# Computing the gathered table row numbers along one partition and spreading them over partitions with a matmul

A Trainium2 kernel in raw Bass, reviewed for correctness before it was run.

## The reference

~~~python
import numpy as np
import jax
import jax.numpy as jnp
def _softmax(x, axis=-1):
    return jax.nn.softmax(x, axis=axis)
def _gelu(x):
    return jax.nn.gelu(x, approximate=True)
def _silu(x):
    return jax.nn.silu(x)
def _sigmoid(x):
    return jax.nn.sigmoid(x)
def _layernorm(x, axis=-1, eps=1e-05):
    m = jnp.mean(x, axis=axis, keepdims=True)
    v = jnp.var(x, axis=axis, keepdims=True)
    return (x - m) / jnp.sqrt(v + eps)
def _scatter_add(tgt, idx, src, axis=0):
    return tgt.at[idx].add(src)
def _segment_sum(src, seg, n):
    return jax.ops.segment_sum(src, seg, n)
kernel_name = 'mk_cond_resid_d1_seqx_r4_102d6b'
def setup_inputs(seed: int=0):
    np.random.seed(seed)
    _w = jnp.asarray
    def _rec_inputs():
        import jax
        import jax.numpy as jnp
        _rk = jax.random.key(seed)
        x = -7.109e-05 + 0.9999 * jax.random.normal(jax.random.fold_in(_rk, 1), (64, 64, 512), jnp.float32)
        _lenS = 64 - jax.random.randint(jax.random.fold_in(_rk, 7), (64,), 0, max(1, 64 // 4) + 1, jnp.int32)
        _lenS2 = 64 - jax.random.randint(jax.random.fold_in(_rk, 8), (64,), 0, max(1, 64 // 4) + 1, jnp.int32)
        itok_B_1_198 = jax.random.randint(jax.random.fold_in(_rk, 11), (64,), 1, 199, jnp.int32)
        return (x, itok_B_1_198)
    x, itok_B_1_198 = _rec_inputs()
    def _L0_cond_setup():
        import jax, jax.numpy as jnp
        import numpy as np
        B, C, T = (128, 64, 512)
        S, D = (200, 64)
        key = jax.random.key(seed)
        k1, k2, k3 = jax.random.split(key, 3)
        x = jax.random.normal(k1, (B, C, T), dtype=jnp.float32)
        conditions = jax.random.randint(k2, (B,), 0, S, dtype=jnp.int64)
        weights = jax.random.normal(k3, (S, C, D), dtype=jnp.float32) / jnp.sqrt(jnp.float32(C))
        return {'x': x, 'conditions': conditions, 'weights': weights}
    _L0_cond_all = _L0_cond_setup()
    _L0_cond_in = {k: v for k, v in _L0_cond_all.items() if k in ('weights',)}
    del _L0_cond_all
    return {'x': x, 'itok_B_1_198': itok_B_1_198, 'L0_cond_weights': _L0_cond_in['weights']}
def reference(x, itok_B_1_198, L0_cond_weights):
    import jax
    import jax.numpy as jnp
    def _L0_cond_ref(x, conditions, weights):
        import jax, jax.numpy as jnp
        import numpy as np
        B, C, T = (128, 64, 512)
        S, D = (200, 64)
        w = weights[conditions]
        return jnp.einsum('bct,bcd->bdt', x, w)
    x = x + _L0_cond_ref(x, itok_B_1_198, L0_cond_weights)
    return x
_drawn_inputs = setup_inputs
def setup_inputs(seed=0):
    import zlib
    import numpy as np
    out = dict(_drawn_inputs(seed))
    spreads = {}
    factors = {}
    for name, (base, spread) in spreads.items():
        noise = np.random.default_rng([zlib.crc32(name.encode()), seed]).standard_normal(out[name].shape)
        drawn = base * np.exp(spread * noise) if base else spread * noise
        out[name] = jnp.asarray(drawn.astype(out[name].dtype))
    for name, factor in factors.items():
        out[name] = (out[name] * factor).astype(out[name].dtype)
    return out
~~~

## The kernel before

This version passed the check below.

~~~python
import concourse.bass as bass
from concourse import mybir
from contextlib import ExitStack
PAIR = 2
def conditioned_residual_kernel(nc: bass.Bass, x: bass.AP, conditions: bass.AP, table: bass.AP, out: bass.AP):
    fp32 = mybir.dt.float32
    i32 = mybir.dt.int32
    ALU = mybir.AluOpType
    P, PAIRS, T = x.shape
    C = D = P // PAIR
    LINE = conditions.shape[2]
    Q = 32
    K = C // Q
    TURNS = PAIRS // 4
    SETS = 2
    TILED = TURNS // 2
    ctx = ExitStack()
    with ctx:
        def sbuf(name, shape, dtype):
            return ctx.enter_context(nc.sbuf_tensor(name, shape, dtype))
        def semaphore(name):
            return ctx.enter_context(nc.semaphore(name))
        x_sb = sbuf("x_sb", [P, PAIRS, T], fp32)
        y_sb = sbuf("y_sb", [P, PAIRS, T], fp32)
        condition_of = sbuf("condition_of", [P, LINE], i32)
        piece = sbuf("piece", [P, K], fp32)
        table_row = sbuf("table_row", [P, 1], i32)
        gathered = sbuf("gathered", [P, D * Q], fp32)
        w_all = sbuf("w_all", [P, D, PAIRS], fp32)
        w_diag = sbuf("w_diag", [P, PAIRS - 4 * TILED, PAIR * D], fp32)
        product = [[ctx.enter_context(nc.psum_tensor(f"product{s}_{h}", [P, 2, T], fp32)) for h in range(PAIR)]
                   for s in range(SETS)]
        x_loaded = [semaphore(f"x_loaded{turn}") for turn in range(TURNS)]
        condition_loaded = semaphore("condition_loaded")
        pieces_set = semaphore("pieces_set")
        rows_known = semaphore("rows_known")
        w_gathered = semaphore("w_gathered")
        identity_added = semaphore("identity_added")
        w_ready = semaphore("w_ready")
        w_zeroed = semaphore("w_zeroed")
        w_placed = semaphore("w_placed")
        multiplied = semaphore("multiplied")
        moved_by_act = semaphore("moved_by_act")
        moved_by_dve = semaphore("moved_by_dve")
        stored = semaphore("stored")
        block = ctx.enter_context(nc.Block())
        def halves(h):
            return slice(h * C, (h + 1) * C)
        def pairs_of(turn):
            return slice(4 * turn, 4 * turn + 4)
        @block.sync
        def _(sp):
            for turn in range(TURNS):
                sp.dma_start(x_sb[:, pairs_of(turn), :], x[:, pairs_of(turn), :]).then_inc(x_loaded[turn], 16)
            for turn in range(TURNS):
                sp.wait_ge(moved_by_act, turn + 1)
                sp.wait_ge(moved_by_dve, turn + 1)
                sp.dma_start(out[:, pairs_of(turn), :], y_sb[:, pairs_of(turn), :]).then_inc(stored, 16)
            sp.wait_ge(stored, 16 * TURNS)
        @block.scalar
        def _(act):
            for h in range(PAIR):
                act.dma_start(condition_of[halves(h), :],
                              bass.AP(conditions.tensor, h * Q * LINE, [[0, K], [LINE, Q], [1, LINE]])
                              ).then_inc(condition_loaded, 16)
            for turn in range(TURNS):
                if turn < TILED:
                    later = slice(4 * turn, 4 * turn + 4)
                    act.wait_ge(w_ready, 1)
                    for h in range(PAIR):
                        nc.scalar.copy(w_diag[halves(h), later, h * D:(h + 1) * D],
                                       w_all[halves(h), :, pairs_of(TILED + turn)].rearrange("p d n -> p n d")
                                       ).then_inc(w_placed, 1)
                act.wait_ge(multiplied, turn + 1)
                nc.scalar.copy(y_sb[:, 4 * turn:4 * turn + 2, :], product[turn % SETS][0][:, :, :]
                               ).then_inc(moved_by_act, 1)
        @block.gpsimd
        def _(pool):
            for q in range(P // Q):
                nc.gpsimd.memset(piece[q * Q:(q + 1) * Q, 0:1], float(1 - q % K)).then_inc(pieces_set, 1)
            pool.wait_ge(pieces_set, 2 * (P // Q))
            nc.gpsimd.memset(w_diag[halves(1), :, 0:D], 0.0).then_inc(w_zeroed, 1)
            pool.wait_ge(rows_known, 1)
            nc.gpsimd.indirect_dma_start(gathered[:, :], None, table,
                                         bass.IndirectOffsetOnAxis(ap=table_row[:, 0:1], axis=0)
                                         ).then_inc(w_gathered, 16)
        @block.tensor
        def _(pe):
            pe.wait_ge(w_ready, 1)
            for turn in range(TURNS):
                pe.wait_ge(x_loaded[turn], 16)
                if turn >= SETS:
                    pe.wait_ge(moved_by_act, turn - SETS + 1)
                    pe.wait_ge(moved_by_dve, turn - SETS + 1)
                if turn == TILED:
                    pe.wait_ge(w_zeroed, 2)
                if turn >= TILED:
                    pe.wait_ge(w_placed, PAIR * (turn - TILED + 1))
                for j in range(2):
                    for g in range(2):
                        n = 4 * turn + 2 * j + g
                        if turn >= TILED:
                            product_of = nc.tensor.matmul(product[turn % SETS][j][:, g, :], w_diag[:, n - 4 * TILED, :],
                                                          x_sb[:, n, :], start=True, stop=True)
                            continue
                        for h in range(PAIR):
                            product_of = nc.tensor.matmul(product[turn % SETS][h][halves(g), j, :],
                                                          w_all[halves(h), :, n], x_sb[halves(h), n, :],
                                                          start=True, stop=True)
                product_of.then_inc(multiplied, 1)
        @block.vector
        def _(dve):
            for q in range(P // Q):
                nc.vector.memset(piece[q * Q:(q + 1) * Q, 1:2], float(q % K)).then_inc(pieces_set, 1)
            nc.vector.memset(w_diag[halves(0), :, D:PAIR * D], 0.0).then_inc(w_zeroed, 1)
            dve.wait_ge(condition_loaded, 16 * PAIR)
            dve.wait_ge(pieces_set, 2 * (P // Q))
            nc.vector.tensor_scalar(table_row[:, :], condition_of[:, 0:1], float(K), piece[:, 1:2],
                                    ALU.mult, ALU.add).then_inc(rows_known, 1)
            dve.wait_ge(w_gathered, 16)
            diagonal = bass.AP(gathered, 0, [[D * Q, P], [Q + 1, Q], [Q * Q, K]])
            nc.vector.tensor_tensor(diagonal, diagonal, piece[:, :].unsqueeze(1).to_broadcast([P, Q, K]), ALU.add
                                    ).then_inc(identity_added, 1)
            dve.wait_ge(identity_added, 1)
            nc.vector.transpose(w_all[:, :, :], gathered[:, :].rearrange("p (d c) -> p d c", d=D)
                                ).then_inc(w_ready, 1)
            for turn in range(TURNS):
                dve.wait_ge(multiplied, turn + 1)
                nc.vector.tensor_copy(y_sb[:, 4 * turn + 2:4 * turn + 4, :], product[turn % SETS][1][:, :, :]
                                      ).then_inc(moved_by_dve, 1)
def kernel(x, itok_B_1_198, L0_cond_weights):
    import numpy as np
    import concourse.bacc as bacc
    from concourse.bass_utils import run_bass_kernel_spmd
    nc = bacc.Bacc("TRN2", target_bir_lowering=False, num_devices=1)
    B, C, T = x.shape
    S, _, D = L0_cond_weights.shape
    Q = 32
    LINE = 16
    x_laid = np.asarray(x).reshape(B // PAIR, PAIR, C, T).transpose(1, 2, 0, 3).reshape(PAIR * C, B // PAIR, T)
    table = np.asarray(L0_cond_weights).reshape(S, C // Q, Q, D).transpose(0, 1, 3, 2).reshape(S * (C // Q), D * Q)
    conditions = np.zeros((PAIR, B // PAIR, LINE), np.int32)
    conditions[:, :, 0] = np.asarray(itok_B_1_198).reshape(B // PAIR, PAIR).T
    arrays = {"x": np.ascontiguousarray(x_laid),
              "conditions": conditions,
              "weights": np.ascontiguousarray(table)}
    args = [nc.dram_tensor(name, a.shape, mybir.dt.from_np(a.dtype), kind="ExternalInput").ap()
            for name, a in arrays.items()]
    out = nc.dram_tensor("out", x_laid.shape, mybir.dt.float32, kind="ExternalOutput").ap()
    conditioned_residual_kernel(nc, *args, out)
    result = run_bass_kernel_spmd(nc, [arrays], core_ids=[0])
    laid = np.asarray(result.results[0]["out"])
    tiled = laid[:, :B // 4].reshape(2, D, B // 16, PAIR, 2, T).transpose(2, 4, 0, 3, 1, 5).reshape(B // 2, D, T)
    whole = laid[:, B // 4:].reshape(PAIR, D, B // 4, T).transpose(2, 0, 1, 3).reshape(B // 2, D, T)
    return np.concatenate([tiled, whole])
~~~

## The change

The kernel used to load the condition indices with two replicating DMAs, one padded line per partition, and compute the table row on every partition. This version loads the 64 indices once, as a compact line on one partition. VectorE forms `K * condition + k` along that line. A one-row fp32 matmul against a single 1.0 spreads the 128 row numbers over 128 partitions in PSUM, and a VectorE copy casts them to int32 for the indirect gather. The aim is a shorter index path before the weight gather, with the rest of the kernel unchanged.

~~~diff
--- before.py
+++ after.py
@@ -7,9 +7,8 @@
     i32 = mybir.dt.int32
     ALU = mybir.AluOpType
     P, PAIRS, T = x.shape
     C = D = P // PAIR
-    LINE = conditions.shape[2]
     Q = 32
     K = C // Q
     TURNS = PAIRS // 4
     SETS = 2
@@ -21,9 +20,12 @@
         def semaphore(name):
             return ctx.enter_context(nc.semaphore(name))
         x_sb = sbuf("x_sb", [P, PAIRS, T], fp32)
         y_sb = sbuf("y_sb", [P, PAIRS, T], fp32)
-        condition_of = sbuf("condition_of", [P, LINE], i32)
+        condition = sbuf("condition", [1, PAIR, Q], i32)
+        piece_along = sbuf("piece_along", [1, PAIR, K, Q], fp32)
+        row_along = sbuf("row_along", [1, PAIR, K, Q], fp32)
+        one = sbuf("one", [1, 1], fp32)
         piece = sbuf("piece", [P, K], fp32)
         table_row = sbuf("table_row", [P, 1], i32)
         gathered = sbuf("gathered", [P, D * Q], fp32)
         w_all = sbuf("w_all", [P, D, PAIRS], fp32)
@@ -31,8 +33,11 @@
         product = [[ctx.enter_context(nc.psum_tensor(f"product{s}_{h}", [P, 2, T], fp32)) for h in range(PAIR)]
                    for s in range(SETS)]
         x_loaded = [semaphore(f"x_loaded{turn}") for turn in range(TURNS)]
         condition_loaded = semaphore("condition_loaded")
+        along_set = semaphore("along_set")
+        rows_along = semaphore("rows_along")
+        rows_spread = semaphore("rows_spread")
         pieces_set = semaphore("pieces_set")
         rows_known = semaphore("rows_known")
         w_gathered = semaphore("w_gathered")
         identity_added = semaphore("identity_added")
@@ -58,12 +63,9 @@
                 sp.dma_start(out[:, pairs_of(turn), :], y_sb[:, pairs_of(turn), :]).then_inc(stored, 16)
             sp.wait_ge(stored, 16 * TURNS)
         @block.scalar
         def _(act):
-            for h in range(PAIR):
-                act.dma_start(condition_of[halves(h), :],
-                              bass.AP(conditions.tensor, h * Q * LINE, [[0, K], [LINE, Q], [1, LINE]])
-                              ).then_inc(condition_loaded, 16)
+            act.dma_start(condition[:, :, :], conditions).then_inc(condition_loaded, 16)
             for turn in range(TURNS):
                 if turn < TILED:
                     later = slice(4 * turn, 4 * turn + 4)
                     act.wait_ge(w_ready, 1)
@@ -85,8 +87,11 @@
                                          bass.IndirectOffsetOnAxis(ap=table_row[:, 0:1], axis=0)
                                          ).then_inc(w_gathered, 16)
         @block.tensor
         def _(pe):
+            pe.wait_ge(rows_along, 1)
+            nc.tensor.matmul(product[0][0][:, 0, 0:1], row_along[:, :, :, :].rearrange("one h k n -> one (h k n)"),
+                             one[:, :], start=True, stop=True).then_inc(rows_spread, 1)
             pe.wait_ge(w_ready, 1)
             for turn in range(TURNS):
                 pe.wait_ge(x_loaded[turn], 16)
                 if turn >= SETS:
@@ -109,15 +114,20 @@
                                                           start=True, stop=True)
                 product_of.then_inc(multiplied, 1)
         @block.vector
         def _(dve):
+            for k in range(K):
+                nc.vector.memset(piece_along[:, :, k, :], float(k)).then_inc(along_set, 1)
+            nc.vector.memset(one[:, :], 1.0).then_inc(along_set, 1)
             for q in range(P // Q):
                 nc.vector.memset(piece[q * Q:(q + 1) * Q, 1:2], float(q % K)).then_inc(pieces_set, 1)
             nc.vector.memset(w_diag[halves(0), :, D:PAIR * D], 0.0).then_inc(w_zeroed, 1)
-            dve.wait_ge(condition_loaded, 16 * PAIR)
-            dve.wait_ge(pieces_set, 2 * (P // Q))
-            nc.vector.tensor_scalar(table_row[:, :], condition_of[:, 0:1], float(K), piece[:, 1:2],
-                                    ALU.mult, ALU.add).then_inc(rows_known, 1)
+            dve.wait_ge(along_set, K + 1)
+            dve.wait_ge(condition_loaded, 16)
+            nc.vector.scalar_tensor_tensor(row_along[:, :, :, :], condition[:, :, :].unsqueeze(2).to_broadcast([1, PAIR, K, Q]),
+                                           float(K), piece_along[:, :, :, :], ALU.mult, ALU.add).then_inc(rows_along, 1)
+            dve.wait_ge(rows_spread, 1)
+            nc.vector.tensor_copy(table_row[:, :], product[0][0][:, 0, 0:1]).then_inc(rows_known, 1)
             dve.wait_ge(w_gathered, 16)
             diagonal = bass.AP(gathered, 0, [[D * Q, P], [Q + 1, Q], [Q * Q, K]])
             nc.vector.tensor_tensor(diagonal, diagonal, piece[:, :].unsqueeze(1).to_broadcast([P, Q, K]), ALU.add
                                     ).then_inc(identity_added, 1)
@@ -135,15 +145,12 @@
     nc = bacc.Bacc("TRN2", target_bir_lowering=False, num_devices=1)
     B, C, T = x.shape
     S, _, D = L0_cond_weights.shape
     Q = 32
-    LINE = 16
     x_laid = np.asarray(x).reshape(B // PAIR, PAIR, C, T).transpose(1, 2, 0, 3).reshape(PAIR * C, B // PAIR, T)
     table = np.asarray(L0_cond_weights).reshape(S, C // Q, Q, D).transpose(0, 1, 3, 2).reshape(S * (C // Q), D * Q)
-    conditions = np.zeros((PAIR, B // PAIR, LINE), np.int32)
-    conditions[:, :, 0] = np.asarray(itok_B_1_198).reshape(B // PAIR, PAIR).T
     arrays = {"x": np.ascontiguousarray(x_laid),
-              "conditions": conditions,
+              "conditions": np.ascontiguousarray(np.asarray(itok_B_1_198).reshape(B // PAIR, PAIR).T[None]),
               "weights": np.ascontiguousarray(table)}
     args = [nc.dram_tensor(name, a.shape, mybir.dt.from_np(a.dtype), kind="ExternalInput").ap()
             for name, a in arrays.items()]
     out = nc.dram_tensor("out", x_laid.shape, mybir.dt.float32, kind="ExternalOutput").ap()
~~~

## The check

The check is the build for the chip, then a run in the instruction-level simulator with its race detector on. The run must end, and the outputs must be finite and agree with the reference within bounds. The ways it can end:

A. it passes
B. a data race: two accesses to the same memory (SBUF, PSUM or DRAM) that nothing orders, a PSUM bank conflict among them
C. a semaphore race: a wait that different increments can meet, or an increment or clear that is not ordered with a wait and can change what the wait sees
D. deadlock or hang: instructions wait on each other for ever, whether the build finds the cycle, the simulator stops, or the run times out
E. NaN or inf turns up in an output or on the way
F. wrong values: finite, but they differ from the reference by more than the check allows
G. a read of memory that was never written or still holds another tile's data, or an access out of bounds
H. the build refuses the kernel: no space, an operand or instruction that the hardware rules do not allow, or a check of the builder such as low-precision accumulation
I. the chip stops the program with an error

## The review, before the run

The sizes are P=128, PAIRS=32, T=512, C=D=64, Q=32, K=2, TURNS=8, TILED=4.

**Layout.** The host array is `reshape(32, 2).T[None]`, shape (1, 2, 32), so `condition[0,h,n]` is the index of batch 2n+h. `row_along` flattens as h*64 + k*32 + n. This is the partition order that the old `condition_of` and `piece[:, 1:2]` gave, so the gather rows are unchanged. Safe.

**Matmul.** The stationary operand is [1,128], the moving operand `one` is [1,1], and the output is [128,1] in bank 0 of `product[0][0]`. Row numbers are at most 397, exact in fp32 and exact after the cast to int32. `start=True` overwrites, and no other accumulation group is open. Safe.

**PSUM reuse.** PE writes `product[0][0]` again in turn 0. The DVE read increments `rows_known`. Pool waits for that and issues the gather, DVE waits on `w_gathered`, and the transpose increments `w_ready`. PE waits `pe.wait_ge(w_ready, 1)` before turn 0, so the read is ordered before the overwrite. Safe.

**The dropped `pieces_set` wait on DVE.** The identity add still reads both columns of `piece`. Pool keeps `pool.wait_ge(pieces_set, 2 * (P // Q))`, all 8 increments, before it issues the gather. DVE then waits `w_gathered`, so all 8 memsets are ordered through Pool and the DMA. Safe.

**Semaphore counts.**
- `along_set` gets K + 1 = 3 increments and DVE waits for 3. This covers `one` for PE as well, through `rows_along`.
- `condition_loaded` gets one DMA of 16 and the wait is 16.
- `rows_along` and `rows_spread` get 1 each and are waited at 1.
- `w_zeroed` and `w_placed` are unchanged.

No wait can be met by a partial mix of increments.

**Deadlock.** DVE signals `rows_along` before it waits on `rows_spread`. PE's first wait is on `rows_along`. There is no cycle.

**Uninitialised reads.** The two memsets cover `piece_along`, the DMA fills `condition`, and the matmul writes all 128 rows that are copied. Safe.

**Space.** SBUF use is about 152 KiB per partition plus small tensors. PSUM stays at eight banks.

**Operand form of the new VectorE instruction.** This place deserves the least trust:
`nc.vector.scalar_tensor_tensor(row_along[...], condition[:, :, :].unsqueeze(2).to_broadcast([1, PAIR, K, Q]), float(K), piece_along[...], ...)`.

The output and `piece_along` are contiguous and can collapse to one run of 128. The broadcast input has free dims [32,2], [0,2], [1,32]. The zero step in the middle merges with neither neighbour, so this operand needs three free dims.

The instruction must carry three tensor patterns, an immediate and two ops. The Trainium skill's page on DVE scalar operands says the layout with three 3-D patterns, `s3s3d3_tt`, has no immediate. The architecture page gives instructions as 64 bytes.

A pattern is a start address plus 16-bit step and count pairs. Assuming a 4-byte address, a 3-D pattern takes 16 bytes and three take 48. That leaves 16 bytes for opcode, semaphore fields, dtypes, channel count and op.

A 4-byte scalar and a second op would hardly fit beside that. The scalar form therefore probably uses 2-D patterns, which cannot encode this input. The layout itself is not shown, so this is an inference.

The old `tensor_scalar` had one tensor input with one free dim. The remaining `tensor_tensor` on `diagonal` uses two free dims and no immediate. Neither shows that three free dims are allowed here.

Issuing one instruction per k would give two-dim operands. The mix of int32 and fp32 inputs looks acceptable, since stream elements are converted on load. Both inputs start at partition 0, so the quadrant rule is met.

Chances: A 0.43, B 0.03, C 0.01, D 0.01, E 0.01, F 0.02, G 0.01, H 0.47, I 0.01.

Forecast: H.

## The result

The version was refused by the build.

~~~text
AssertionError: scalar_tensor_tensor: in0 lowers to [[64, 1], [32, 2], [0, 2], [1, 32]], which has 3 free dimensions of more than one element; the compiler back end takes at most two besides the partition dimension (contiguous dimensions merge: slice or rearrange the operand so that they do, or issue one scalar_tensor_tensor per outer index) (the compiler back end: "ScalarTensorTensor instruction requires 2D or 3D inputs")
  line 157, in kernel: conditioned_residual_kernel(nc, *args, out)
  line 116, in conditioned_residual_kernel: @block.vector
  line 126, in _: nc.vector.scalar_tensor_tensor(row_along[:, :, :, :], condition[:, :, :].unsqueeze(2).to_broadcast([1, PAIR, K, Q]),
~~~

## The repair

A later version passed the same check. Against the failing version:

~~~diff
--- before.py
+++ after.py
@@ -22,7 +22,6 @@
         x_sb = sbuf("x_sb", [P, PAIRS, T], fp32)
         y_sb = sbuf("y_sb", [P, PAIRS, T], fp32)
         condition = sbuf("condition", [1, PAIR, Q], i32)
-        piece_along = sbuf("piece_along", [1, PAIR, K, Q], fp32)
         row_along = sbuf("row_along", [1, PAIR, K, Q], fp32)
         one = sbuf("one", [1, 1], fp32)
         piece = sbuf("piece", [P, K], fp32)
@@ -34,7 +33,7 @@
                    for s in range(SETS)]
         x_loaded = [semaphore(f"x_loaded{turn}") for turn in range(TURNS)]
         condition_loaded = semaphore("condition_loaded")
-        along_set = semaphore("along_set")
+        one_set = semaphore("one_set")
         rows_along = semaphore("rows_along")
         rows_spread = semaphore("rows_spread")
         pieces_set = semaphore("pieces_set")
@@ -88,7 +87,8 @@
                                          ).then_inc(w_gathered, 16)
         @block.tensor
         def _(pe):
-            pe.wait_ge(rows_along, 1)
+            pe.wait_ge(one_set, 1)
+            pe.wait_ge(rows_along, K)
             nc.tensor.matmul(product[0][0][:, 0, 0:1], row_along[:, :, :, :].rearrange("one h k n -> one (h k n)"),
                              one[:, :], start=True, stop=True).then_inc(rows_spread, 1)
             pe.wait_ge(w_ready, 1)
@@ -115,16 +115,14 @@
                 product_of.then_inc(multiplied, 1)
         @block.vector
         def _(dve):
-            for k in range(K):
-                nc.vector.memset(piece_along[:, :, k, :], float(k)).then_inc(along_set, 1)
-            nc.vector.memset(one[:, :], 1.0).then_inc(along_set, 1)
+            nc.vector.memset(one[:, :], 1.0).then_inc(one_set, 1)
             for q in range(P // Q):
                 nc.vector.memset(piece[q * Q:(q + 1) * Q, 1:2], float(q % K)).then_inc(pieces_set, 1)
             nc.vector.memset(w_diag[halves(0), :, D:PAIR * D], 0.0).then_inc(w_zeroed, 1)
-            dve.wait_ge(along_set, K + 1)
             dve.wait_ge(condition_loaded, 16)
-            nc.vector.scalar_tensor_tensor(row_along[:, :, :, :], condition[:, :, :].unsqueeze(2).to_broadcast([1, PAIR, K, Q]),
-                                           float(K), piece_along[:, :, :, :], ALU.mult, ALU.add).then_inc(rows_along, 1)
+            for k in range(K):
+                nc.vector.tensor_scalar(row_along[:, :, k, :], condition[:, :, :], float(K), float(k), ALU.mult, ALU.add
+                                        ).then_inc(rows_along, 1)
             dve.wait_ge(rows_spread, 1)
             nc.vector.tensor_copy(table_row[:, :], product[0][0][:, 0, 0:1]).then_inc(rows_known, 1)
             dve.wait_ge(w_gathered, 16)
@@ -149,7 +147,7 @@
     x_laid = np.asarray(x).reshape(B // PAIR, PAIR, C, T).transpose(1, 2, 0, 3).reshape(PAIR * C, B // PAIR, T)
     table = np.asarray(L0_cond_weights).reshape(S, C // Q, Q, D).transpose(0, 1, 3, 2).reshape(S * (C // Q), D * Q)
     arrays = {"x": np.ascontiguousarray(x_laid),
-              "conditions": np.ascontiguousarray(np.asarray(itok_B_1_198).reshape(B // PAIR, PAIR).T[None]),
+              "conditions": np.ascontiguousarray(np.asarray(itok_B_1_198).reshape(1, B // PAIR, PAIR).transpose(0, 2, 1)),
               "weights": np.ascontiguousarray(table)}
     args = [nc.dram_tensor(name, a.shape, mybir.dt.from_np(a.dtype), kind="ExternalInput").ap()
             for name, a in arrays.items()]
~~~

## Which parts matter

Each of these was run through the same check:

- only the part of the repair at lines 124 to 127 (from `dve.wait_ge(along_set, K + 1)`) of the failing version: failed with a data race ("RaceCondition: Single-core race (core 0) / READ(row_along) without proper synchronization with prior op WRITE(row_along) which is DVE instruction #10, but this READ is only synchronized with DVE instructions through #9. / Prior Instruction I-218 : DVE TensorScalarPtr out=[dt.float32@row_along_set+32:[[128, 1], [64, 2], [1, 32]]] in=[dt.int32@condition_set:[[64, 1], [1, 64]], 2, 1] op0=AluOpType.mult reverse0=False op1=AluOpType.add reverse1=False apply_transpose=False is_tensor_scalar_addr=False is_scalar_tensor_tensor=False is_tensor_tensor_scan=False n")
- only the part of the repair at lines 152 to 152 (from `"conditions": np.ascontiguousarray(np.asarray(itok_B_1_198).reshape(B `) of the failing version: was refused by the build, as before
- the repair without its part at lines 25 to 25 (from `piece_along = sbuf("piece_along", [1, PAIR, K, Q], fp32)`) of the failing version: passed the check
- the repair without its part at lines 91 to 91 (from `pe.wait_ge(rows_along, 1)`) of the failing version: failed with a data race ("RaceCondition: Single-core race (core 0) / READ(row_along) without proper synchronization with prior op WRITE(row_along) which is DVE instruction #8, but this READ is only synchronized with DVE instructions through #7. / Prior Instruction I-216 : DVE TensorScalarPtr out=[dt.float32@row_along_set+32:[[128, 1], [64, 2], [1, 32]]] in=[dt.int32@condition_set:[[64, 1], [1, 64]], 2, 1] op0=AluOpType.mult reverse0=False op1=AluOpType.add reverse1=False apply_transpose=False is_tensor_scalar_addr=False is_scalar_tensor_tensor=False is_tensor_tensor_scan=False ne")
- the repair without its part at lines 152 to 152 (from `"conditions": np.ascontiguousarray(np.asarray(itok_B_1_198).reshape(B `) of the failing version: passed the check

## Why

The refused instruction is the `scalar_tensor_tensor` that writes `row_along`, and the operand at fault is `condition[:, :, :].unsqueeze(2).to_broadcast([1, PAIR, K, Q])`. `condition` has shape [1, 2, 32], so `h` has step 32 and count 2, and `n` has step 1 and count 32. The unsqueeze and broadcast put `k` between them with step 0 and count 2. This is the message's `[[64, 1], [32, 2], [0, 2], [1, 32]]`, whose first pair is the partition.

Two neighbouring dims merge only when the outer step equals the inner step times the inner count. For `h` over `k` that needs 32 = 0·2, and for `k` over `n` it needs 0 = 1·32. Neither holds, so three free dims of more than one element remain. The message says that the back end takes at most two besides the partition for this instruction.

The output and `piece_along` have the same logical shape, but their steps are 64, 32 and 1, so they merge into one run of 128. Only the broadcast input breaks the limit.

The repair replaces this with a loop over `k` of `tensor_scalar(row_along[:, :, k, :], condition[:, :, :], float(K), float(k), ...)`. The constant `k` becomes an immediate, so neither the broadcast nor `piece_along` is needed. The race messages print the new operands: the input is `[1, 64]` and the output `[64, 2], [1, 32]`, at most two free dims. The operand itself is gone, so this is a cure and does not merely silence the check.

The part with the loop alone, lines 124 to 127, which also drops the wait on `along_set`, builds but fails with a data race. There are now K = 2 writes, each incrementing `rows_along`, while PE still has `pe.wait_ge(rows_along, 1)`. The matmul can therefore start after the first write.

The instruction numbers agree. In that run eight memsets come first on VectorE (K, then `one`, then four for `piece`, then `w_diag`). The `k` = 0 write is #9 and the `k` = 1 write, at `row_along_set+32`, is #10. The read is ordered only through #9.

The full repair without line 91 gives the same race two numbers lower, #8 against #7, because the two `piece_along` memsets are gone. The change at line 91 is thus needed as a consequence of the split. It is no part of the original fault.

The host array at line 152 has nothing to do with it. `reshape(32, 2).T[None]` and `reshape(1, 32, 2).transpose(0, 2, 1)` hold the same values in the same shape. That line alone is still refused, and the repair without it passes. Removing the `piece_along` tensor at line 25 is cleanup, since the repair without that part also passes.

Some points are not settled. No run has only the loop together with `pe.wait_ge(rows_along, K)` (not run). Line 91 changes two waits at once, and no run isolates `pe.wait_ge(one_set, 1)`. Replacing `along_set` by `one_set` was not isolated. Keeping `scalar_tensor_tensor` and issuing one per outer index, as the message proposes, is not run. The message also does not say why the limit is two free dims.

## On a chip

The build refuses the kernel, so no program reaches a chip, and the message quotes the compiler back end's own rule for this instruction. What the hardware would do with such an operand is not shown by any run or skill page.

## The review in hindsight

The review forecast H and named the right operand. The deciding step was working out the lowered dims by hand: "The broadcast input has free dims [32,2], [0,2], [1,32]. The zero step in the middle merges with neither neighbour". The message prints the same pairs. It also noted that the output and `piece_along` collapse to one run, which isolates the broadcast, and its suggested "one instruction per k" is the form the repair takes.

The weaker step is the one from three dims to refusal. It rests on a byte count with an assumed address size and an assumed instruction layout. The Trainium skill's page on DVE scalar operands says only that the layout with three 3-D patterns has no immediate. The review marked this as an inference. The result confirms the limit of two free dims and leaves the byte count unconfirmed.

## What to carry to other kernels

When an operand gains a broadcast through `unsqueeze` and `to_broadcast`, write out its [step, count] pairs and merge neighbours only where the outer step equals the inner step times the inner count. A step-0 dim between two real dims usually merges with neither, and `scalar_tensor_tensor` takes at most two free dims besides the partition. If one instruction is then split into K that each increment its semaphore, recount every wait on that semaphore: here the runs that left the wait at 1 instead of K failed with a data race.
